# A change to a kernel

A Trainium2 kernel in raw Bass. Each change is traced through the code before it is run; then its result is given, and at the end why.

## The inputs

From the reference program:

~~~python
kernel_name = 'mk_vit_tower_d1_tok_img512_r4_bef040'
~~~

The reference program's inputs, by name, type and shape:

~~~text
x: float32 [128, 3, 224, 224]
L0_tok_W: float32 [128, 2352]
L0_tok_b: float32 [128]
L0_tok_class_token: float32 [1, 128]
L0_tok_pos_embed: float32 [65, 128]
L0_attn_W_ih: float32 [512, 128]
L0_attn_W_hh: float32 [512, 128]
L0_attn_b_ih: float32 [512]
L0_attn_b_hh: float32 [512]
L0_ffn_router_w: float32 [16, 128]
L0_ffn_router_b: float32 [16]
L0_ffn_w1: float32 [16, 512, 128]
L0_ffn_b1: float32 [16, 512]
L0_ffn_w2: float32 [16, 128, 512]
L0_ffn_b2: float32 [16, 128]
~~~

## The kernel

This version passes the check below. Parts that the changes do not touch are left out, as marked.

~~~python
from contextlib import ExitStack
import numpy as np
import concourse.bass as bass
from concourse import mybir
P = 128
B, C, IMG, GRID, HID = 128, 3, 224, 8, 128
PATCH = IMG // GRID
IN_D = C * PATCH * PATCH
T = GRID * GRID + 1
KC = IN_D // P
KREST = IN_D - KC * P
KBIAS = 64
KS = 9
E, FF = 16, 512
FC = FF // P
TOKENS = T * B
HALVES = 2
ROWS = HALVES * P
CAP = TOKENS + ROWS
TILES_B = (2 * TOKENS - E) // ROWS + E
# ... lines 21 to 31 stand in the diff
PACK, SEND = 7, 14
NO_TOKEN = 1 << 20
CT = 5
C_ID, C_TRI, C_ONE, C_IOTA, C_EBASE, C_TOK, C_BSC, C_POW, C_J = np.cumsum([0, P, P, P, U * E, E, T, 4, 1]).tolist()
C_END = C_J + TILES_B
def constants():
    c = np.zeros((P, C_END), np.float32)
    c[:, C_ID:C_TRI] = np.eye(P)
    c[:, C_TRI:C_ONE] = np.triu(np.ones((P, P)), 1)
# ... lines 41 to 47 stand in the diff
    return c
class At:
    def __init__(self, reg, at, width):
        self.reg, self.at, self.width = reg, at, width
    def __add__(self, k):
        return At(self.reg, self.at + k, self.width)
    def __sub__(self, k):
        return self + -k
    def within(self, low, high):
        return self.reg is not None or low <= self.at <= high
    def val(self):
        return self.at if self.reg is None else self.reg * self.width + self.at
    def mod(self, m):
        assert self.width % m == 0 or self.reg is None
        return self.at % m
    def div(self, m):
        assert self.width % m == 0 or self.reg is None
        return self.at // m if self.reg is None else self.reg * (self.width // m) + self.at // m
def tower(nc, x, w, w_rest, cls, pos, w_ih, w_hh, b_ih, b_hh, rw, rb, we, b1, b2, const, out):
    F32, F16, I32 = mybir.dt.float32, mybir.dt.float16, mybir.dt.int32
    ALU, ACT, AX = mybir.AluOpType, mybir.ActivationFunctionType, mybir.AxisListType
    ctx = ExitStack()
    with ctx:
        def sb(name, shape, dt=F32):
            return ctx.enter_context(nc.sbuf_tensor(name, shape, dt))
        def sem(name):
            return ctx.enter_context(nc.semaphore(name))
        sent = nc.dram_tensor("sent", [E * CAP + ROWS, ROW], F32, kind="Internal").ap()
        back = nc.dram_tensor("back", [2 * TOKENS, HID], F32, kind="Internal").ap()
        cst = sb("cst", [P, C_END])
        ident16 = sb("ident16", [P, P], F16)
        tri16 = sb("tri16", [P, P], F16)
        ones16 = sb("ones16", [P, P], F16)
# ... lines 81 to 88 left out
        wih = sb("wih", [HID, 4, HID])
        whh = sb("whh", [HID, 4, HID])
        lbias = sb("lbias", [HID, 3, 4])
        rws = sb("rws", [HID, E])
        rbs = sb("rbs", [P, U, E])
        ex_hi = sb("ex_hi", [P, E, 2, FF], F16)
        ex_lo = sb("ex_lo", [P, E, 2, FF], F16)
        ex_raw = sb("ex_raw", [P, 4, PIECE])
        b1s = sb("b1s", [P, E * FC])
        b2r = sb("b2r", [P, 4, HID])
        h0 = sb("h0", [P, 4, HID])
        stats = sb("stats", [P, 2, 6])
        mv = sb("mv", [P, 2, 2])
# ... lines 102 to 108 stand in the diff
        cb = sb("cb", [HID, B])
        tc = sb("tc", [HID, B])
        h2 = sb("h2", [HID, 2, B])
        h1 = sb("h1", [P, T, HID])
        yn = sb("yn", [P, NY, HID])
        ynT = sb("ynT", [HID, 2, B])
        pay = sb("pay", [P, NY, ROW])
        lg = sb("lg", [P, U, E])
        pr = sb("pr", [P, U, E])
        pr2 = sb("pr2", [P, U, E])
        cand = sb("cand", [P, U, E])
        oh = sb("oh", [P, 2, U, E])
        mask16 = sb("mask16", [P, U, E], F16)
# ... lines 122 to 128 stand in the diff
        slot_own = sb("slot_own", [P, 2, U], I32)
        tabs = sb("tabs", [P, 12, E])
        tabi = sb("tabi", [1, 2, TILES_B], I32)
        padi = sb("padi", [1, E], I32)
        pad = sb("pad", [P, HALVES, ROW])
# ... lines 134 to 138 left out
        xt = [part(HALVES * ROW).rearrange("p (a w) -> p a w", a=HALVES) for _ in range(4)]
# ... lines 140 to 143 left out
        xTs = [part(ROWS).bitcast(F16) for _ in range(2)]
# ... lines 145 to 149 left out
        bank = [ctx.enter_context(nc.psum_tensor(f"bank{i}", [P, 512], F32)) for i in range(8)]
        ps_tok = bank[0:2]
        ps_gate = bank[2:4]
        ps_T, ps_h, ps_logit, ps_rank = bank[4:8]
        ps_down = bank[0:2]
        ps_in = [b[:, 0:ROWS].bitcast(F16) for b in bank[6:8]]
        def ps_up(n, c):
            b = bank[2 + 2 * n.mod(2) + c // 2]
            return b[:, c % 2 * ROWS:(c % 2 + 1) * ROWS]
        const_in = sem("const_in")
        w_in = sem("w_in")
        ones_in = sem("ones_in")
        setup_act = sem("setup_act")
        setup_dve = sem("setup_dve")
        setup_pool = sem("setup_pool")
        x_in = [sem(f"x_in{i}") for i in range(NX)]
        pos_in = [sem(f"pos_in{i}") for i in range(NPOS)]
# ... lines 167 to 173 stand in the diff
        yn_done = sem("yn_done")
        pay_hi, pay_lo = sem("pay_hi"), sem("pay_lo")
# ... lines 176 to 182 stand in the diff
        pads_sp, pads_act = sem("pads_sp"), sem("pads_act")
        xt_in = [sem(f"xt_in{i}") for i in range(4)]
        b2_in = [sem(f"b2_in{i}") for i in range(4)]
# ... lines 186 to 192 stand in the diff
        out_done = sem("out_done")
        N_CONST = 9
        R_EXP, R_MASK, R = 3, 18, 25
        LAST_SLOT = T - 1 + 6
        def slots(eng, step, width, first, start, high, last):
            bodies = (high + 1 - start) // width
            for n in range(first, start):
                step(At(None, n, width))
            with eng.Fori(0, bodies) as i:
                for n in range(start, start + width):
                    step(At(i, n, width))
            for n in range(start + bodies * width, last + 1):
                step(At(None, n, width))
        def slots_a(eng, step, start, high, last=LAST_SLOT):
# ... lines 207 to 218 stand in the diff
            there = [k for k, t in ((0, n + 2), (1, n - 1)) if t.within(0, T - 1)]
            return slice(there[0], there[-1] + 1) if there else None
        def normed(n):
            return (n + 3).val()
        def wait_alone(eng, s, v):
            v = v if isinstance(v, int) else eng.snap(v)
            eng.wait_ge(const_in, 16 * N_CONST)
# ... lines 226 to 231 stand in the diff
        @block.sync
        def _(sp):
            for dst, src in ((cst[:, :], const),
                             (wih[:, :, :], w_ih), (whh[:, :, :], w_hh), (lbias[:, 0, :], b_ih),
                             (lbias[:, 1, :], b_hh), (rws[:, :], rw),
                             (rbs[:, :, :], rb.partition_broadcast(P)), (h0[:, 3, :], cls.partition_broadcast(P)),
                             (b1s[:, :], b1)):
                sp.dma_start(dst, src).then_inc(const_in, 16)
            def step(n):
                t = n + 6
                if t.within(1, T - 1):
                    if t.reg is None and t.at == 1:
                        sp.wait_ge(setup_dve, 1)
                    if t.reg is not None or t.at > NX:
                        sp.wait_ge(tok_done, (t - NX).val())
                        sp.wait_ge(lo_done, (t - NX).val())
# ... lines 248 to 255 left out
                if t.within(0, T - 1):
                    if t.reg is not None or t.at >= NPOS:
                        through(sp, h0_done, t - NPOS)
                    sp.dma_start(posr[:, t.mod(NPOS), :],
                                 pos[bass.ds(t.val(), 1), :].rearrange("a h -> (a h)").partition_broadcast(P)
                                 ).then_inc(pos_in[t.mod(NPOS)], 16)
                if n.within(0, PIECES - 1):
                    if n.reg is not None or n.at >= 4:
                        through(sp, ex_lo_done, n - 4)
                    sp.dma_start(ex_raw[:, n.mod(4), :], we[:, bass.ds(n.val() * PIECE, PIECE)]
                                 ).then_inc(ex_in[n.mod(4)], 16)
            slots_a(sp, step, 4, T - 7)
            sp.wait_ge(plan_done, 1)
# ... lines 269 to 275 stand in the diff
                j = n + 3
                if j.within(0, TILES_B - 1):
                    if j.reg is not None or j.at >= 4:
                        through(sp, in_ps, j - 4)
                        through(sp, dst_b, j - 4)
                    row = sp.value_load(tabi[0:1, 1, bass.ds(j.val(), 1)], min_val=0, max_val=E * CAP)
                    sp.dma_start(xt[j.mod(4)], rows_of(sent, row)).then_inc(xt_in[j.mod(4)], 16)
                j = n + 1
                if j.within(0, TILES_B - 1):
                    if j.reg is not None or j.at >= 4:
                        through(sp, y_done, j - 4)
                    e = sp.value_load(tabi[0:1, 0, bass.ds(j.val(), 1)], min_val=0, max_val=E - 1)
                    sp.dma_start(b2r[:, j.mod(4), :],
                                 b2[bass.ds(e, 1), :].rearrange("a h -> (a h)").partition_broadcast(P)
                                 ).then_inc(b2_in[j.mod(4)], 16)
            slots_b(sp, step_b, 3, TILES_B - 4)
            for q in range(4):
                sp.wait_ge(y_out[q], 16 * HALVES * len(range(q, TILES_B, 4)))
            steps = T // CT
            def load(m):
                q = m % NX
                if m >= NX:
# ... lines 298 to 305 stand in the diff
                sp.wait_ge(add_b, (m + 1) * CT)
                sp.dma_start(out[:, m * CT:(m + 1) * CT, :], h1[:, m * CT:(m + 1) * CT, :]).then_inc(out_done, 16)
                if m + NX < steps:
                    load(m + NX)
            sp.wait_ge(out_done, 16 * steps)
        @block.scalar
        def _(act):
# ... lines 313 to 315 left out
            act.activation(whi[:, :, :], ws[:, 0:KS, :], ACT.Copy, scale=W_SCALE)
            act.activation(ws[:, KS:KC, :], ws[:, KS:KC, :], ACT.Copy, scale=W_SCALE)
            act.activation(ws[0:KBIAS + 1, KC, :], ws[0:KBIAS + 1, KC, :], ACT.Copy,
                           scale=W_SCALE).then_inc(setup_act, 1)
            act.wait_ge(const_in, 16 * N_CONST)
# ... lines 321 to 334 stand in the diff
                    through(act, yT_ps, t)
                    if t.reg is not None or t.at >= 2:
                        through(act, logit_ps, t - 2)
                    act.activation(ynT[:, t.mod(2), :], ps_T[:, P:2 * P], ACT.Copy).then_inc(yT_done, 1)
                t = n + 4
                split = t.within(1, T - 1)
                if split:
                    q, r = (t - 1).mod(NX), (t - 1).mod(2)
                    patches_in(act, t)
                    if t.reg is not None or t.at > 2:
                        act.wait_ge(tok_done, (t - 2).val())
                    act.activation(xhi[r][:, 0:KS // 2, :], xraw[q][:, 0:KS // 2, :], ACT.Copy)
                if n.within(0, T - 1):
                    through(act, c_done, n)
                    act.activation(tc[:, :], c2[:, :], ACT.Tanh, scale=0.5).then_inc(tc_done, 1)
                at = group_at(n)
                if at:
                    g, t0, m = at
                    act.wait_ge(r_dve, g.val() * R + R_EXP)
                    act.activation(pr[:, 0:m, :], lg[:, 0:m, :], ACT.Exp).then_inc(r_exp, 1)
                if split:
                    act.activation(xhi[r][:, KS // 2:KS, :], xraw[q][:, KS // 2:KS, :], ACT.Copy).then_inc(hi_done, 1)
                t = n + 2
                if t.within(0, T - 1):
# ... lines 359 to 372 stand in the diff
                row = act.value_load(padi[0:1, e:e + 1], min_val=0, max_val=E * CAP - ROWS)
                act.dma_start(rows_of(sent, row), pad[:, :, :]).then_inc(pads_act, 16)
            def step_b(n):
                j = n + 1
                if j.within(0, TILES_B - 1):
                    through(act, in_ps, j)
                    if j.reg is not None or j.at >= 2:
                        through(act, up_ps, j - 2)
                    act.activation(xTs[j.mod(2)], ps_in[j.mod(2)], ACT.Copy).then_inc(in_done, 1)
                if n.within(0, TILES_B - 1):
                    e = act.value_load(tabi[0:1, 0, bass.ds(n.val(), 1)], min_val=0, max_val=E - 1)
# ... lines 384 to 386 left out
                    for c in range(FC):
                        last = act.activation(hf[n.mod(2)][:, c * ROWS:(c + 1) * ROWS], ps_up(n, c), ACT.Gelu,
                                              bias=b1s[:, bass.ds(e * FC + c, 1)], scale=1.0 / E_SCALE)
                    last.then_inc(gelu_done, 1)
            slots_b(act, step_b, 2, TILES_B - 2)
        @block.vector
        def _(dve):
# ... lines 394 to 397 left out
            dve.memset(c2[:, :], 0.0).then_inc(setup_dve, 1)
            dve.memset(slot[:, :, :], 0)
            dve.memset(h2[:, 1, :], 0.0)
            dve.wait_ge(setup_act, 1)
            dve.scalar_tensor_tensor(wlo[:, :, :].rearrange("p a b -> p (a b)"),
                                     ws[:, 0:KS, :].rearrange("p a b -> p (a b)"), W_SCALE,
                                     whi[:, :, :].rearrange("p a b -> p (a b)"), ALU.mult,
# ... lines 405 to 418 stand in the diff
                    src0 = h0[:, t0.mod(4), :]
                    dve.wait_ge(pos_in[t0.mod(NPOS)], (t0.div(NPOS) + 1) * 16)
                    if t0.reg is None and t0.at == 0:
                        dve.tensor_tensor(src0, h0[:, 3, :], posr[:, 0, :], ALU.mult).then_inc(h0_done, 1)
                    else:
                        dve.wait_ge(tok_done, t0.val())
                        dve.scalar_tensor_tensor(src0, ps_tok[t0.mod(2)][:, 0:HID], 1.0 / W_SCALE,
                                                 posr[:, t0.mod(NPOS), :], ALU.mult, ALU.mult).then_inc(h0_done, 1)
                if post:
                    through(dve, h_ps, t1)
                    src1 = h1[:, bass.ds(t1.val(), 1), :].rearrange("p a h -> p (a h)")
                    dve.scalar_tensor_tensor(src1, ps_h[:, 0:P], 0.5, h0[:, t1.mod(4), :], ALU.mult,
                                             ALU.add).then_inc(h1_done, 1)
                if pre:
                    wait_alone(dve, h0_done, (t0 + 1).val())
# ... lines 434 to 437 left out
                if pre:
                    wait_alone(dve, st1, (t0 + 1).val())
# ... lines 440 to 444 left out
                if both:
                    ins.then_inc(moments, 1)
                    dve.wait_ge(moments, normed(n))
                    dve.tensor_scalar(veps[:, both], mv[:, both, 1], EPS, None, ALU.add).then_inc(veps_done, 1)
                if n.within(0, T - 1):
                    through(dve, gates_done, n)
                    dve.scalar_tensor_tensor(ca[:, :], gate[:, 1, :], 1.0, c2[:, :], ALU.add,
                                             ALU.mult).then_inc(ca_done, 1)
                    dve.scalar_tensor_tensor(cb[:, :], gate[:, 0, :], 1.0, gate[:, 2, :], ALU.add,
                                             ALU.mult).then_inc(cb_done, 1)
                    through(dve, cb_done, n)
                    through(dve, ca_done, n)
                    dve.scalar_tensor_tensor(c2[:, :], ca[:, :], 0.5, cb[:, :], ALU.mult, ALU.add).then_inc(c_done, 1)
# ... lines 458 to 471 left out
                if n.within(0, T - 1):
                    through(dve, tc_done, n)
                    dve.scalar_tensor_tensor(h2[:, n.mod(2), :], gate[:, 3, :], 1.0, tc[:, :], ALU.add,
                                             ALU.mult).then_inc(h_done, 1)
                t = n + 4
                if t.within(1, T - 1):
                    q, r = (t - 1).mod(NX), (t - 1).mod(2)
                    dve.wait_ge(hi_done, t.val())
                    dve.tensor_tensor(xlo[r][:, :, :], xraw[q][:, 0:KS, :], xhi[r][:, :, :],
                                      ALU.subtract).then_inc(lo_done, 1)
                for k, route in enumerate((route_softmax, route_first_mask, route_second_mask, route_slots)):
                    if group_at(n - k):
                        route(*group_at(n - k))
            class Group:
                def __init__(self, g, t0, m, count):
                    self.g, self.m, self.count = g, m, count
                    self.L, self.Q, self.Q2, self.K, self.iota = (
                        a[:, 0:m, :] for a in (lg, pr, pr2, cand, cst[:, C_IOTA:C_EBASE].rearrange(
# ... lines 490 to 496 stand in the diff
                def seen(self):
                    dve.wait_ge(r_dve, self.g.val() * R + self.count)
                def wide(self, row):
                    return row.unsqueeze(2).to_broadcast([P, self.m, E])
                def find(self, k, q):
                    self.by(dve.tensor_reduce(self.most[k], q, AX.X, ALU.max))
                    self.seen()
                    self.by(dve.tensor_tensor(self.L, q, self.wide(self.most[k]), ALU.is_lt))
                    self.seen()
                    self.by(dve.scalar_tensor_tensor(lines(self.K), lines(self.L), float(E), lines(self.iota),
# ... lines 507 to 514 left out
            def route_logits(g, t0, m):
                dve.wait_ge(logit_ps, (t0 + m).val())
                if g.reg is not None or g.at >= 1:
                    dve.wait_ge(r_dve, g.val() * R)
                dve.tensor_tensor(lg[:, 0:m, :], ps_logit[:, 0:m * E].rearrange("p (t e) -> p t e", e=E),
                                  rbs[:, 0:m, :], ALU.add).then_inc(r_dve, 1)
# ... lines 521 to 548 left out
            def route_second_mask(g, t0, m):
                r = Group(g, t0, m, R_EXP + 12)
                r.seen()
                r.mask(1)
                r.by(dve.tensor_tensor(mask16[:, 0:m, :], r.OH[0], r.OH[1], ALU.add))
                assert r.count == R_MASK
            def route_slots(g, t0, m):
                r = Group(g, t0, m, R_MASK)
                dve.wait_ge(r_rank, (g + 1).val())
# ... lines 558 to 564 stand in the diff
                r.by(dve.tensor_reduce(slotf[:, 0, 0:m], r.K, AX.X, ALU.add))
                r.by(dve.tensor_reduce(slotf[:, 1, 0:m], r.Q2, AX.X, ALU.add))
                r.seen()
                if g.reg is not None or g.at >= 1:
                    dve.wait_ge(ids_done, g.val())
                r.by(dve.tensor_copy(slot[:, :, 0:m], slotf[:, :, 0:m]))
                assert r.count == R
            slots_a(dve, step, 1 + NY, T - 5)
            done = [0]
            def by(ins):
                ins.then_inc(plan, 1)
# ... lines 576 to 582 stand in the diff
            seen()
            by(dve.memset(pad[:, :, HID:HID + 1].bitcast(I32), NO_TOKEN))
            whole = [tabs[:, k, :].bitcast(I32) for k in (1, 2)]
            by(dve.tensor_scalar(whole[0], tabs[:, 0, :], float(ROWS - 1), None, ALU.add))
            seen()
            by(dve.tensor_scalar(whole[1], whole[0], ROWS.bit_length() - 1, ROWS.bit_length() - 1, ALU.logical_shift_right, ALU.logical_shift_left))
            seen()
            by(dve.tensor_copy(tabs[:, 3, :], whole[1]))
# ... lines 591 to 616 left out
            dve.tensor_scalar(tabi[:, 1, :], tabj[0:1, 1, :], float(E * CAP), None, ALU.min).then_inc(plan_done, 1)
            def step_b(n):
                if n.within(0, TILES_B - 1):
                    q = n.mod(4)
                    dve.wait_ge(xt_in[q], (n.div(4) + 1) * 16)
                    if n.reg is not None or n.at >= 4:
                        dve.wait_ge(y_out[q], n.div(4) * 16 * HALVES)
                    dve.tensor_scalar(dsto[q], xt[q][:, :, HID + 1], tabj[:, 0, bass.ds(n.val(), 1)],
                                      float(TOKENS), ALU.not_equal, ALU.mult).then_inc(dst_a, 1)
                j = n - 2
                if j.within(0, TILES_B - 1):
                    q = j.mod(4)
                    through(dve, down_ps, j)
                    dve.wait_ge(b2_in[q], (j.div(4) + 1) * 16)
                    dve.scalar_tensor_tensor(yo[q], ps_down[j.mod(2)][:, 0:HALVES * HID].rearrange(
                                                 "p (a h) -> p a h", a=HALVES), 1.0 / E_SCALE,
                                             b2r[:, q, :].unsqueeze(1).to_broadcast([P, HALVES, HID]), ALU.mult,
                                             ALU.add).then_inc(y_done, 1)
                if n.within(0, TILES_B - 1):
# ... lines 636 to 640 left out
                    dve.tensor_tensor(hlo[n.mod(4)], hf[n.mod(2)], hhi[n.mod(4)], ALU.subtract).then_inc(hlo_done, 1)
            slots_b(dve, step_b, 6, TILES_B - 1)
            for m in range(T // CT):
                q = m % NX
                dve.wait_ge(bk_in[q], 32 * (m // NX + 1))
                for k, s in ((0, add_a), (1, add_b)):
                    for i in range(CT):
                        t = m * CT + i
                        if k == 1:
                            dve.wait_ge(add_a, t + 1)
                        dve.scalar_tensor_tensor(h1[:, t, :], bk[q][:, k * CT + i, :], gates[:, k, t:t + 1],
                                                 h1[:, t, :], ALU.mult, ALU.add).then_inc(s, 1)
        @block.gpsimd
        def _(pool):
            pool.wait_ge(const_in, 16 * N_CONST)
            def step(n):
# ... lines 657 to 670 stand in the diff
                    pool.tensor_tensor(rstd[:, both], veps[:, both],
                                       cst[:, C_POW:C_POW + 1].to_broadcast([P, both.stop - both.start]),
                                       ALU.pow).then_inc(rstd_done, 1)
# ... lines 674 to 690 stand in the diff
                    flat_hi = ex_hi[:, :, :, :].rearrange("p e m f -> p (e m f)")
                    flat_lo = ex_lo[:, :, :, :].rearrange("p e m f -> p (e m f)")
                    here = bass.ds(piece.val() * PIECE, PIECE)
                    pool.tensor_tensor(flat_lo[:, here], ex_raw[:, piece.mod(4), :], flat_hi[:, here],
                                       ALU.subtract).then_inc(ex_lo_done, 1)
                if sends:
                    for k in range(2):
# ... lines 698 to 711 stand in the diff
                j = n - 2
                sends = j.within(0, TILES_B - 1)
                if sends:
                    through(pool, dst_b, j)
                    through(pool, y_done, j)
                if n.within(0, TILES_B - 1):
                    through(pool, dst_a, n)
                    q = n.mod(4)
                    pool.tensor_tensor(dsti[q], dsto[q], xt[q][:, :, HID].bitcast(I32), ALU.add).then_inc(dst_b, 1)
                if sends:
                    q = j.mod(4)
                    for k in range(HALVES):
                        pool.indirect_dma_start(back, bass.IndirectOffsetOnAxis(ap=dsti[q][:, k:k + 1], axis=0),
                                                yo[q][:, k, :], None, bounds_check=2 * TOKENS - 1,
                                                oob_is_err=False).then_inc(y_out[q], 16)
            pool.wait_ge(plan_done, 1)
            slots_b(pool, step_b, 6, TILES_B - 1)
# ... lines 729 to 735 stand in the diff
                for c in range(a, b):
                    if c < KS:
                        parts = [(l[r][:, c, :], w_[:, c, :]) for l, w_ in ((xhi, whi), (xhi, wlo), (xlo, whi))]
                    else:
                        rows = slice(0, P if c < KC else KBIAS + 1)
                        parts = [(xraw[q][rows, c, :], ws[rows, c, :])]
                    for k, (l, w_) in enumerate(parts):
                        last = pe.matmul(bank_of, l, w_, start=(c == KS and k == 0), stop=(c == KS - 1 and k == 2))
                return last
            def step(n):
                if n.within(0, T - 1):
                    if n.reg is not None or n.at >= 1:
                        through(pe, h_done, n - 1)
                    for g in range(4):
                        last = pe.matmul(ps_gate[n.mod(2)][:, g * B:(g + 1) * B], whh[:, g, :],
                                         h2[:, (n - 1).mod(2), :], start=False, stop=True, skip_group_check=True)
                    last.then_inc(gates_ps, 1)
                t = n - 1
                if t.within(0, T - 1):
                    through(pe, h_done, t)
                    if t.reg is not None or t.at >= 1:
                        through(pe, h1_done, t - 1)
                    pe.transpose(ps_h[:, 0:P], h2[:, t.mod(2), :], ident).then_inc(h_ps, 1)
                t = n - 2
# ... lines 760 to 789 stand in the diff
                if proj:
                    patches_in(pe, t)
                    if t.reg is not None or t.at > 2:
                        through(pe, h0_done, t - 2)
# ... lines 794 to 798 left out
                if t.within(0, T - 1):
                    through(pe, xn_done, t)
                    if t.reg is not None or t.at >= 4:
                        through(pe, yT_done, t - 4)
                    pe.transpose(ps_T[:, 0:P], xn[:, t.mod(2), :], ident).then_inc(xT_ps, 1)
# ... lines 804 to 816 stand in the diff
            pe.wait_ge(plan_done, 1)
            pe.wait_ge(ex_lo_done, PIECES)
            pe.wait_ge(gates_done, T)
            pe.wait_ge(yT_done, T)
            expert = [pe.alloc_register(f"expert{i}") for i in range(4)]
            def step_b(n):
# ... lines 823 to 854 stand in the diff
                            for a in range(HALVES):
                                h = h_[j.mod(4)][:, c * ROWS + a * P:c * ROWS + (a + 1) * P]
                                last = pe.matmul(ps_down[j.mod(2)][:, a * HID:(a + 1) * HID], h, w2,
# ... lines 858 to 863 stand in the diff
    from concourse.bass_utils import run_bass_kernel_spmd as run
    a = {k: np.asarray(v) for k, v in inputs.items()}
    def whole(v):
        return np.ascontiguousarray(v)
    x = a["x"].reshape(B, C, GRID, PATCH, GRID, PATCH).transpose(2, 4, 1, 3, 5, 0)
    w = a["L0_tok_W"].T
    w1 = a["L0_ffn_w1"].transpose(2, 0, 1)
    w2 = a["L0_ffn_w2"].reshape(E, HID, FC, P).transpose(3, 0, 2, 1)
    arrays = {
        "x": whole(x).reshape((T - 1) * IN_D, B),
# ... lines 874 to 896 left out
~~~

## The check

Each version is built for the chip and then run in the instruction-level simulator with its race detector on. The run must end, and the outputs must be finite and agree with the reference within bounds. A version can fail by a data race, a semaphore race, a deadlock, NaN or inf, wrong values, a read of memory that it has not written, or a refusal by the build. The simulator fills memory that was never written with NaN and refuses most reads of bytes that still belong to an earlier tile. The race detector takes semaphore waits and drains, with what follows from them, as order. Queue order serves between TensorE's matmuls and transposes, except in the row-tile case below; on another engine it does not order a compute instruction's write after an earlier compute instruction's read, whatever the distance. It also counts as data races, when nothing orders them, two engines on one PSUM bank and 32-partition quadrant, reads included; two matmuls from different row tiles of one tiling mode into one bank and quadrant; and two Pool instructions in which different Q7 cores both read or both write the same 16 partitions, the cores being counted from each operand's start partition. A wait on an engine's compute instruction covers its earlier compute instructions. Most reads of SBUF or PSUM bytes last written under another tensor's name are refused, padding included.

## Change 1, to the kernel above

~~~diff
--- before.py
+++ after.py
@@ -21,11 +21,14 @@
 ROW = HID + 2
 EPS = 1e-5
 W_SCALE = 1024.0
+G_SCALE = 256.0
 E_SCALE = 256.0
 PIECE = 256
 PIECES = E * 2 * FF // PIECE
 U = 8
-UB = 4
+U_END = 4
+GROUPS = 1 + (T - 1 - 2 * U_END) // U + 2
+UB = 8
 NX = 4
 NPOS = 4
 NY = 8
@@ -41,7 +44,7 @@
     c[:, C_ONE:C_IOTA] = 1.0
     c[:, C_IOTA:C_EBASE] = np.tile(np.arange(E), U)
     c[:, C_EBASE:C_TOK] = np.arange(E) * CAP
-    c[:, C_TOK:C_BSC] = np.arange(P)[:, None] + P * np.arange(T)
+    c[:, C_TOK:C_BSC] = T * np.arange(P)[:, None] + np.arange(T)
     c[:, C_POW] = -0.5
     c[:, C_BSC:C_POW] = [0.5, 0.5, 1.0, 0.5]
     c[:, C_J:] = ROWS * np.arange(TILES_B)
@@ -102,7 +105,10 @@
         veps = sb("veps", [P, 2])
         rstd = sb("rstd", [P, 2])
         xn = sb("xn", [P, 2, HID])
-        xnT = sb("xnT", [HID, 2, B])
+        xT_hi = sb("xT_hi", [HID, 2, B], F16)
+        xT_lo = sb("xT_lo", [HID, 2, B], F16)
+        wih_hi = sb("wih_hi", [HID, 4, HID], F16)
+        wih_lo = sb("wih_lo", [HID, 4, HID], F16)
         gate = sb("gate", [HID, 4, B])
         c2 = sb("c2", [HID, B])
         ca = sb("ca", [HID, B])
@@ -122,7 +128,7 @@
         rank = sb("rank", [P, U, E])
         red = sb("red", [P, 8, U])
         gates = sb("gates", [P, 2, T])
-        first = sb("first", [P, T])
+        tag = sb("tag", [P, T, 2])
         count = sb("count", [P, E])
         slotf = sb("slotf", [P, 2, U])
         slot = sb("slot", [P, 2, U], I32)
@@ -167,7 +173,7 @@
         hi_done, lo_done, tok_done = sem("hi_done"), sem("lo_done"), sem("tok_done")
         h0_done, xn_done = sem("h0_done"), sem("xn_done")
         st1, st2, moments, veps_done, rstd_done = (sem(s) for s in ("st1", "st2", "moments", "veps_done", "rstd_done"))
-        xT_ps, xT_done = sem("xT_ps"), sem("xT_done")
+        xT_ps, xT_hi_done, xT_lo_done = sem("xT_ps"), sem("xT_hi_done"), sem("xT_lo_done")
         gates_ps, gates_done = sem("gates_ps"), sem("gates_done")
         ca_done, cb_done, c_done, tc_done, h_done = sem("ca_done"), sem("cb_done"), sem("c_done"), sem("tc_done"), sem("h_done")
         h_ps, h1_done = sem("h_ps"), sem("h1_done")
@@ -176,7 +182,8 @@
         yT_ps, yT_done = sem("yT_ps"), sem("yT_done")
         logit_ps = sem("logit_ps")
         r_dve, r_exp, r_rank = sem("r_dve"), sem("r_exp"), sem("r_rank")
-        slots_done, ids_done, sent_done = sem("slots_done"), sem("ids_done"), sem("sent_done")
+        ids_done = sem("ids_done")
+        sent_done = [sem(f"sent_done{i}") for i in range(NY)]
         ex_in = [sem(f"ex_in{i}") for i in range(4)]
         ex_hi_done, ex_lo_done = sem("ex_hi_done"), sem("ex_lo_done")
         plan, plan_done = sem("plan"), sem("plan_done")
@@ -186,7 +193,7 @@
         in_ps, in_done = sem("in_ps"), sem("in_done")
         up_ps, gelu_done, hhi_done, hlo_done = sem("up_ps"), sem("gelu_done"), sem("hhi_done"), sem("hlo_done")
         down_ps, y_done = sem("down_ps"), sem("y_done")
-        dst_p, dst_a, dst_b = sem("dst_p"), sem("dst_a"), sem("dst_b")
+        tagged, dst_a, dst_b = sem("tagged"), sem("dst_a"), sem("dst_b")
         y_out = [sem(f"y_out{i}") for i in range(4)]
         bk_in = [sem(f"bk_in{i}") for i in range(NX)]
         add_a, add_b = sem("add_a"), sem("add_b")
@@ -207,12 +214,23 @@
             slots(eng, step, U, -5, start, high, last)
         def slots_b(eng, step, start, high):
             slots(eng, step, UB, -3, start, high, TILES_B + 2)
+        END = GROUPS - 2
+        T_END = T - 2 * U_END
         def group_at(n):
             if n.reg is None and n.at == 3:
                 return At(None, 0, 1), At(None, 0, U), 1
+            if n.reg is None and n.at in (T_END + U_END + 2, T - 1 + 3):
+                k = (n.at - 3) // U_END - (T_END - 1) // U_END - 1
+                return At(None, END + k, 1), At(None, T_END + k * U_END, U), U_END
             if n.at % U == 3 and n.at >= 11:
                 return At(n.reg, n.at // U, 1), n - 10, U
             return None
+        def place(t):
+            if t.reg is None and t.at == 0:
+                return At(None, 0, 1), 0
+            if t.reg is None and t.at >= T_END:
+                return At(None, END + (t.at - T_END) // U_END, 1), (t.at - T_END) % U_END
+            return At(t.reg, (t.at - 1) // U + 1, 1), (t.at - 1) % U
         def through(eng, s, t):
             eng.wait_ge(s, (t + 1).val())
         def norms(n):
@@ -226,6 +244,8 @@
             eng.wait_ge(s, v)
         def rows_of(region, row):
             return region[bass.ds(row, ROWS), :].rearrange("(p a) w -> p a w", a=HALVES)
+        def rows_sent(eng, t):
+            eng.wait_ge(sent_done[t.mod(NY)], (t.div(NY) + 1) * 32)
         def patches_in(eng, t):
             eng.wait_ge(x_in[(t - 1).mod(NX)], ((t - 1).div(NX) + 1) * 32)
         block = ctx.enter_context(nc.Block())
@@ -269,7 +289,8 @@
             for e in range(0, E, 2):
                 row = sp.value_load(padi[0:1, e:e + 1], min_val=0, max_val=E * CAP - ROWS)
                 sp.dma_start(rows_of(sent, row), pad[:, :, :]).then_inc(pads_sp, 16)
-            sp.wait_ge(sent_done, 32 * T)
+            for t in range(T - NY, T):
+                rows_sent(sp, At(None, t, U))
             sp.wait_ge(pads_sp, 16 * E // 2)
             sp.wait_ge(pads_act, 16 * (E // 2 + 1))
             def step_b(n):
@@ -298,8 +319,8 @@
                     sp.wait_ge(add_b, (m - NX + 1) * CT)
                 for k in range(2):
                     sp.dma_start(bk[q][:, k * CT:(k + 1) * CT, :],
-                                 back[k * TOKENS + m * CT * P:k * TOKENS + (m + 1) * CT * P, :].rearrange(
-                                     "(t b) h -> b t h", b=P)).then_inc(bk_in[q], 16)
+                                 back[k * TOKENS:(k + 1) * TOKENS, :].rearrange("(b t) h -> b t h", t=T)
+                                 [:, m * CT:(m + 1) * CT, :]).then_inc(bk_in[q], 16)
             for m in range(NX):
                 load(m)
             for m in range(steps):
@@ -321,14 +342,16 @@
             act.activation(ident16[:, :], cst[:, C_ID:C_TRI], ACT.Copy)
             act.activation(tri16[:, :], cst[:, C_TRI:C_ONE], ACT.Copy)
             act.activation(ones16[:, :], cst[:, C_ONE:C_IOTA], ACT.Copy)
-            act.activation(whh[:, :, :], whh[:, :, :], ACT.Copy, scale=0.5).then_inc(setup_act, 1)
-            act.wait_ge(setup_dve, 4)
+            act.activation(whh[:, :, :], whh[:, :, :], ACT.Copy, scale=0.5 * G_SCALE)
+            act.activation(wih_hi[:, :, :], wih[:, :, :], ACT.Copy, scale=G_SCALE).then_inc(setup_act, 1)
+            act.wait_ge(setup_dve, 5)
             def step(n):
                 if n.within(0, T - 1):
                     through(act, gates_ps, n)
                     for g in range(4):
                         last = act.activation(gate[:, g, :], ps_gate[n.mod(2)][:, g * B:(g + 1) * B], ACT.Tanh,
-                                              bias=lbias[:, 2, g:g + 1], scale=1.0 if g == 2 else 0.5)
+                                              bias=lbias[:, 2, g:g + 1],
+                                              scale=(1.0 if g == 2 else 0.5) / G_SCALE)
                     last.then_inc(gates_done, 1)
                 t = n - 2
                 if t.within(0, T - 1):
@@ -359,14 +382,22 @@
                     through(act, xT_ps, t)
                     if t.reg is not None or t.at >= 2:
                         through(act, gates_ps, t - 2)
-                    act.activation(xnT[:, t.mod(2), :], ps_T[:, 0:P], ACT.Copy).then_inc(xT_done, 1)
+                    act.activation(xT_hi[:, t.mod(2), :], ps_T[:, 0:P], ACT.Copy).then_inc(xT_hi_done, 1)
+                t = n - PACK
+                if t.within(0, T - 1):
+                    if t.reg is not None or t.at >= NY:
+                        rows_sent(act, t - NY)
+                    through(act, yn_done, t)
+                    act.activation(pay[:, t.mod(NY), 0:HID].bitcast(F16)[:, 0:HID], yn[:, t.mod(NY), :],
+                                   ACT.Copy).then_inc(pay_hi, 1)
                 if n.within(0, PIECES - 1):
                     act.wait_ge(ex_in[n.mod(4)], (n.div(4) + 1) * 16)
                     piece = ex_raw[:, n.mod(4), :]
                     flat_hi = ex_hi[:, :, :, :].rearrange("p e m f -> p (e m f)")
                     act.activation(flat_hi[:, bass.ds(n.val() * PIECE, PIECE)], piece, ACT.Copy, scale=E_SCALE)
                     act.activation(piece, piece, ACT.Copy, scale=E_SCALE).then_inc(ex_hi_done, 1)
-            slots_a(act, step, 5, T - 5)
+            slots_a(act, step, U + PACK, T - 5, T - 1 + PACK)
+            act.activation(tc[:, 0:1], tc[:, 0:1], ACT.Gelu)
             act.wait_ge(plan_done, 1)
             act.dma_start(rows_of(sent, E * CAP), pad[:, :, :]).then_inc(pads_act, 16)
             for e in range(1, E, 2):
@@ -405,14 +436,25 @@
                                      ALU.subtract).then_inc(setup_dve, 1)
             dve.wait_ge(const_in, 16 * N_CONST)
             dve.tensor_copy(count[:, :], cst[:, C_EBASE:C_TOK])
+            dve.tensor_copy(tag[:, :, 0].bitcast(I32), cst[:, C_TOK:C_BSC])
             dve.tensor_tensor(lbias[:, 2, :], lbias[:, 0, :], lbias[:, 1, :], ALU.add).then_inc(setup_dve, 1)
             dve.wait_ge(setup_dve, 3)
             dve.tensor_tensor(lbias[:, 2, :], lbias[:, 2, :], cst[:, C_BSC:C_POW], ALU.mult).then_inc(setup_dve, 1)
+            dve.wait_ge(setup_act, 2)
+            dve.scalar_tensor_tensor(wih_lo[:, :, :].rearrange("p a b -> p (a b)"),
+                                     wih[:, :, :].rearrange("p a b -> p (a b)"), G_SCALE,
+                                     wih_hi[:, :, :].rearrange("p a b -> p (a b)"), ALU.mult,
+                                     ALU.subtract).then_inc(setup_dve, 1)
             def scaled(t, k, src, dst, s_out):
                 dve.tensor_scalar(dst, src, mv[:, k, 0:1], rstd[:, k:k + 1], ALU.subtract, ALU.mult).then_inc(s_out, 1)
             def step(n):
                 if group_at(n):
                     route_logits(*group_at(n))
+                t = n + 1
+                if t.within(0, T - 1):
+                    through(dve, xT_hi_done, t)
+                    dve.tensor_tensor(xT_lo[:, t.mod(2), :], ps_T[:, 0:P], xT_hi[:, t.mod(2), :],
+                                      ALU.subtract).then_inc(xT_lo_done, 1)
                 t0, t1 = n + 2, n - 1
                 pre, post = t0.within(0, T - 1), t1.within(0, T - 1)
                 if pre:
@@ -490,7 +532,7 @@
                             "p (t e) -> p t e", e=E)))
                     self.OH = [oh[:, k, 0:m, :] for k in range(2)]
                     self.most = [gates[:, k, bass.ds(t0.val(), m)] for k in range(2)]
-                    self.which = (first[:, bass.ds(t0.val(), m)], red[:, 3, 0:m])
+                    self.which = (tag[:, bass.ds(t0.val(), m), 1], red[:, 3, 0:m])
                 def by(self, ins):
                     ins.then_inc(r_dve, 1)
                     self.count += 1
@@ -558,7 +600,7 @@
                 r.by(dve.tensor_tensor(rank[:, 0:m, :], ps_rank[:, 0:m * E].rearrange("p (t e) -> p t e", e=E),
                                        count[:, :].unsqueeze(1).to_broadcast([P, m, E]), ALU.add))
                 r.seen()
-                r.by(dve.tensor_tensor(count[:, :], count[:, :], ps_rank[:, P:P + E], ALU.add))
+                r.by(dve.tensor_tensor(count[:, :], count[:, :], ps_rank[:, m * E:(m + 1) * E], ALU.add))
                 r.by(dve.tensor_tensor(r.K, rank[:, 0:m, :], r.OH[0], ALU.mult))
                 r.by(dve.tensor_tensor(r.Q2, rank[:, 0:m, :], r.OH[1], ALU.mult))
                 r.seen()
@@ -576,7 +618,7 @@
                 done[0] += 1
             def seen():
                 dve.wait_ge(plan, done[0])
-            dve.wait_ge(r_dve, R * (1 + (T - 1) // U))
+            dve.wait_ge(r_dve, R * GROUPS)
             by(dve.tensor_copy(padi[:, :], count[0:1, :]))
             by(dve.tensor_tensor(tabs[:, 0, :], count[:, :], cst[:, C_EBASE:C_TOK], ALU.subtract))
             by(dve.memset(pad[:, :, :], 0.0))
@@ -657,14 +699,12 @@
                 sent_t = n - SEND
                 sends = sent_t.within(0, T - 1)
                 if sends:
-                    if sent_t.reg is None and sent_t.at == 0:
-                        g, col = At(None, 0, 1), 0
-                    else:
-                        g, col = At(sent_t.reg, (sent_t.at - 1) // U + 1, 1), (sent_t.at - 1) % U
+                    g, col = place(sent_t)
                     if col == 0:
                         pool.wait_ge(r_dve, (g.val() + 1) * R)
-                        if sent_t.reg is not None or sent_t.at >= 1:
-                            pool.wait_ge(sent_done, sent_t.val() * 32)
+                        for k in range(1, NY + 1):
+                            if sent_t.reg is not None or sent_t.at >= k:
+                                rows_sent(pool, sent_t - k)
                 both = norms(n)
                 if both:
                     pool.wait_ge(veps_done, normed(n))
@@ -674,17 +714,12 @@
                 if sends:
                     if col == 0:
                         pool.tensor_copy(slot_own[:, :, :], slot[:, :, :]).then_inc(ids_done, 1)
-                    pool.tensor_copy(pay[:, sent_t.mod(NY), HID + 1:HID + 2],
-                                     first[:, bass.ds(sent_t.val(), 1)]).then_inc(dst_p, 1)
+                    pool.tensor_copy(pay[:, sent_t.mod(NY), HID:ROW].bitcast(I32),
+                                     tag[:, bass.ds(sent_t.val(), 1), :].rearrange("p a w -> p (a w)").bitcast(I32)
+                                     ).then_inc(tagged, 1)
                     pool.wait_ge(ids_done, (g + 1).val())
-                    through(pool, dst_p, sent_t)
+                    through(pool, tagged, sent_t)
                     through(pool, pay_lo, sent_t)
-                t = n - PACK
-                packs = t.within(0, T - 1)
-                if packs:
-                    through(pool, yn_done, t)
-                    if t.reg is not None or t.at >= NY:
-                        pool.wait_ge(sent_done, (t - NY + 1).val() * 32)
                 piece = n - 1
                 if piece.within(0, PIECES - 1):
                     through(pool, ex_hi_done, piece)
@@ -698,14 +733,12 @@
                         pool.indirect_dma_start(
                             sent, bass.IndirectOffsetOnAxis(ap=slot_own[:, k, col:col + 1], axis=0),
                             pay[:, sent_t.mod(NY), :], None, bounds_check=E * CAP - 1, oob_is_err=False
-                        ).then_inc(sent_done, 16)
-                if packs:
-                    q = t.mod(NY)
-                    halves = pay[:, q, 0:HID].bitcast(F16)
-                    pool.tensor_copy(halves[:, 0:HID], yn[:, q, :]).then_inc(pay_hi, 1)
-                    pool.tensor_copy(pay[:, q, HID:HID + 1].bitcast(I32), cst[:, bass.ds(t.val() + C_TOK, 1)])
+                        ).then_inc(sent_done[sent_t.mod(NY)], 16)
+                t = n - PACK
+                if t.within(0, T - 1):
+                    halves = pay[:, t.mod(NY), 0:HID].bitcast(F16)
                     through(pool, pay_hi, t)
-                    pool.tensor_tensor(halves[:, HID:2 * HID], yn[:, q, :], halves[:, 0:HID],
+                    pool.tensor_tensor(halves[:, HID:2 * HID], yn[:, t.mod(NY), :], halves[:, 0:HID],
                                        ALU.subtract).then_inc(pay_lo, 1)
             slots_a(pool, step, SEND + 1, PIECES - 1, T - 1 + SEND)
             def step_b(n):
@@ -729,7 +762,7 @@
         @block.tensor
         def _(pe):
             pe.wait_ge(setup_act, 2)
-            pe.wait_ge(setup_dve, 4)
+            pe.wait_ge(setup_dve, 5)
             ident = cst[:, C_ID:C_TRI]
             def project(t, a, b):
                 bank_of, q, r = ps_tok[t.mod(2)][:, 0:HID], (t - 1).mod(NX), (t - 1).mod(2)
@@ -760,30 +793,28 @@
                 if t.within(0, T - 1):
                     through(pe, yn_done, t)
                     if (t + 3).within(0, T - 1):
-                        through(pe, xT_done, t + 3)
+                        through(pe, xT_lo_done, t + 3)
                     if t.reg is not None or t.at >= 1:
                         through(pe, yT_done, t - 1)
                     pe.transpose(ps_T[:, P:2 * P], yn[:, t.mod(NY), :], ident).then_inc(yT_ps, 1)
                 t = n + 1
                 if t.within(0, T - 1):
-                    through(pe, xT_done, t)
+                    through(pe, xT_lo_done, t)
                     if t.reg is not None or t.at >= 2:
                         through(pe, gates_done, t - 2)
                     for g in range(4):
-                        pe.matmul(ps_gate[t.mod(2)][:, g * B:(g + 1) * B], wih[:, g, :], xnT[:, t.mod(2), :],
-                                  start=(g == 0), stop=False, skip_group_check=True)
+                        for k, (w_, r) in enumerate(((wih_hi, xT_hi), (wih_hi, xT_lo), (wih_lo, xT_hi))):
+                            pe.matmul(ps_gate[t.mod(2)][:, g * B:(g + 1) * B], w_[:, g, :], r[:, t.mod(2), :],
+                                      start=(g == 0 and k == 0), stop=False, skip_group_check=True)
                 at = group_at(n - 3)
                 if at:
                     g, t0, m = at
                     pe.wait_ge(r_dve, g.val() * R + R_MASK)
                     pe.matmul(ps_rank[:, 0:m * E], tri16[:, :], mask16[:, 0:m, :], start=True, stop=False,
                               skip_group_check=True)
-                    for k in range(1, m):
-                        pe.matmul(ps_rank[:, k * E:m * E], ones16[:, :], mask16[:, 0:m - k, :], start=False,
-                                  stop=False, skip_group_check=True)
-                    for k in range(m):
-                        last = pe.matmul(ps_rank[:, P:P + E], ones16[:, :], mask16[:, k, :], start=False,
-                                         stop=True, skip_group_check=True)
+                    for k in range(1, m + 1):
+                        last = pe.matmul(ps_rank[:, k * E:(m + 1) * E], ones16[:, :], mask16[:, 0:m + 1 - k, :],
+                                         start=False, stop=(k == m), skip_group_check=True)
                     last.then_inc(r_rank, 1)
                 t = n + 3
                 proj = t.within(1, T - 1)
@@ -804,13 +835,9 @@
                 t = n - 2
                 if t.within(0, T - 1):
                     through(pe, yT_done, t)
-                    if t.reg is None and t.at == 0:
-                        col = 0
-                    else:
-                        col = (t.at - 1) % U
-                        if col == 0:
-                            g = At(t.reg, (t.at - 1) // U, 1)
-                            pe.wait_ge(r_dve, g.val() * R + 1)
+                    g, col = place(t)
+                    if col == 0 and t.at > 0:
+                        pe.wait_ge(r_dve, (g - 1).val() * R + 1)
                     pe.matmul(ps_logit[:, col * E:(col + 1) * E], ynT[:, t.mod(2), :], rws[:, :], start=True,
                               stop=True).then_inc(logit_ps, 1)
             slots_a(pe, step, 7, T - 4)
@@ -823,32 +850,16 @@
                 j = n + 1
                 if j.within(0, TILES_B - 1):
                     pe.wait_ge(xt_in[j.mod(4)], (j.div(4) + 1) * 16)
-                    if j.reg is not None or j.at >= 2:
-                        through(pe, in_done, j - 2)
                     for a in range(HALVES):
                         parts = xt[j.mod(4)][:, a, 0:HID].bitcast(F16)
                         for k in range(2):
                             last = pe.transpose(ps_in[j.mod(2)][:, k * ROWS + a * P:k * ROWS + (a + 1) * P],
                                                 parts[:, k * P:(k + 1) * P], ident16[:, :])
                     last.then_inc(in_ps, 1)
-                if n.within(0, TILES_B - 1):
-                    pe.reg_load(expert[n.mod(4)], tabi[0:1, 0, bass.ds(n.val(), 1)])
-                    e = pe.snap(expert[n.mod(4)], min_val=0, max_val=E - 1)
-                    through(pe, in_done, n)
-                    if n.reg is not None or n.at >= 2:
-                        through(pe, gelu_done, n - 2)
-                    x_hi, x_lo = xTs[n.mod(2)][:, 0:ROWS], xTs[n.mod(2)][:, ROWS:2 * ROWS]
-                    for c in range(FC):
-                        for k, (w_, r) in enumerate(((ex_hi, x_hi), (ex_hi, x_lo), (ex_lo, x_hi))):
-                            w1 = w_[:, bass.ds(e, 1), 0, c * P:(c + 1) * P].rearrange("p a f -> p (a f)")
-                            last = pe.matmul(ps_up(n, c), w1, r, start=(k == 0), stop=(k == 2))
-                    last.then_inc(up_ps, 1)
                 j = n - 2
                 if j.within(0, TILES_B - 1):
                     e = pe.snap(expert[j.mod(4)], min_val=0, max_val=E - 1)
                     through(pe, hlo_done, j)
-                    if j.reg is not None or j.at >= 2:
-                        through(pe, y_done, j - 2)
                     for c in range(FC):
                         for k, (h_, w_) in enumerate(((hhi, ex_hi), (hlo, ex_hi), (hhi, ex_lo))):
                             w2 = w_[:, bass.ds(e, 1), 1, c * HID:(c + 1) * HID].rearrange("p a f -> p (a f)")
@@ -858,6 +869,16 @@
                                                  start=(c == 0 and k == 0 and a == 0), stop=(c == FC - 1 and k == 2),
                                                  skip_group_check=True)
                     last.then_inc(down_ps, 1)
+                if n.within(0, TILES_B - 1):
+                    pe.reg_load(expert[n.mod(4)], tabi[0:1, 0, bass.ds(n.val(), 1)])
+                    e = pe.snap(expert[n.mod(4)], min_val=0, max_val=E - 1)
+                    through(pe, in_done, n)
+                    x_hi, x_lo = xTs[n.mod(2)][:, 0:ROWS], xTs[n.mod(2)][:, ROWS:2 * ROWS]
+                    for c in range(FC):
+                        for k, (w_, r) in enumerate(((ex_hi, x_hi), (ex_hi, x_lo), (ex_lo, x_hi))):
+                            w1 = w_[:, bass.ds(e, 1), 0, c * P:(c + 1) * P].rearrange("p a f -> p (a f)")
+                            last = pe.matmul(ps_up(n, c), w1, r, start=(k == 0), stop=(k == 2))
+                    last.then_inc(up_ps, 1)
             slots_b(pe, step_b, 4, TILES_B - 2)
 def kernel(**inputs):
     import concourse.bacc as bacc
~~~

### Trace

1. Hunks in order.
 - Constants: `G_SCALE`, `U_END=4`, `GROUPS`, `UB` 4→8; token ids become `T*p + t`.
 - Buffers: `xnT` becomes fp16 `xT_hi`/`xT_lo`; `wih_hi`/`wih_lo` are new; `first` becomes `tag[P,T,2]`.
 - Semaphores: `xT_done` splits into hi/lo, `sent_done` becomes eight, `tagged` replaces `dst_p`.
 - `group_at`/`place`: two short tail groups.
 - SP: send waits, reads of `back`.
 - Scalar: gate scaling, fp16 split, packing, a Gelu after phase A.
 - Vector: `tag` ids, `wih_lo`, `xT_lo`, total-count columns, `R*GROUPS`.
 - Pool: send waits, tag copy; packing reduced to the low half.
 - Tensor: three-part gate matmuls, new rank sums, `place`, reordered `step_b` with three waits gone.

2. Groups. T=65, `T_END`=57, `GROUPS`=1+56//8+2=10, `END`=8. Group 0 is token 0 and groups 1..7 are tokens 1..56 (n=11..59). At n=63, k=15-14-1=0: group 8, tokens 57..60. At n=67, k=16-14-1=1: group 9, tokens 61..64. Vector loops over 9..56 and unrolls the rest, so both have `reg is None`. Group 7 ends at n=62, group 8 takes 63..66, group 9 67..70, which is `LAST_SLOT`. The final wait is 25*10=250, matching.

3. Could the logits of a short group deadlock? At n=63 Vector waits for `logit_ps`≥61, so token 60, issued at PE step 62. PE token 61 (step 63, col 0, g=9) waits for r_dve ≥ 8*25+1, the first instruction of Vector's step 63. No cycle. Token 57 waits for 7*25+1, met at Vector step 59. For the loop, t.at 9 gives g=2, hence 1*25+1, the old number.

4. Rank sums. With m=8, `tri16` writes columns 0:128 with start. Then k=1..8 writes k*16:144 from `mask16[:, 0:9-k]`, so both sides have (9-k)*16 columns. Block j receives masks j-1..0; block 8 receives all eight. Block m is first written with start=False after the bank's bits were cleared, so it overwrites, as the Trainium skill states for PSUM. Vector reads `m*E:(m+1)*E`; for m=1 that is 16:32, the block written. The counts are right.

5. Setup counts. Vector increments `setup_dve` at c2, wlo, lbias, lbias again, and wih_lo: five. Scalar's second `setup_act` follows `wih_hi`, and only afterwards does it wait for 5; Vector waits for 2 before `wih_lo`. No mutual wait. PE waits for both. The `tag` id copy precedes a counted Vector instruction.

6. Gate values. PSUM holds 256 times the pre-activation; `(0.5)/G_SCALE` and `1/G_SCALE` undo it and the bias is untouched. `whh` gets 0.5*256, consistent with h2 being doubled. Only g=0,k=0 starts, so the other regions overwrite and then add. The dropped lo*lo product is about 2^-22 relative.

7. `ps_T` is now read by two engines, with PE writing the other half of that bank. Scalar's `xT_hi(t)` precedes Vector's `xT_lo(t)` by `through(dve, xT_hi_done, t)`. At step n, PE's yT(n-2) waits for `xT_lo_done` of n+1, so no Vector read overlaps. The next x transpose follows the `through(pe, xT_lo_done, t)` for n+1 in the same step and `yT_done` of t-4. (Its own t is on a left-out line; Scalar's `t = n + 2` fits.) Tail: yT(62..64) skip the wait, but xT_lo(64) was waited for at yT(61). Ordered throughout.

8. Two-deep `xT_hi`/`xT_lo`: Scalar waits for `gates_ps` t-2. That token's matmuls had waited for `xT_lo_done`, covering Vector's read of the same slot, and Vector's own write follows `xT_hi_done(t)`, hence that same wait.

9. Packing. Pool lost its `yn_done` and send waits. Is its write over `pay` still ordered after the old DMA? Scalar does `rows_sent(act, t - NY)` and `through(act, yn_done, t)` before `pay_hi`, and Pool waits for `pay_hi` before the low half. The tag copy comes seven Pool steps later, behind that wait. Words: hi 64, lo 64, tags 2, total 130=ROW, all written. Vector's reuse wait for `yn` is left out; `pay_lo` still follows both reads.

10. Could Scalar's send wait close a cycle? At Scalar step t+7 it needs token t-8, sent at Pool step t+6. That step needs Vector step t+6 for veps, Scalar step t+5 for ex_hi and, at col 0, r_dve from Vector step t+5. All are earlier than Scalar step t+7.

11. `sent_done` counts. Two DMAs give 32 per token. For token 57: slot 1, (7+1)*32=256, from tokens 1,9..57. For 64: slot 0, 288 from nine tokens. Pool's first loop body has t-k from 0 to -7; div -1 gives a wait for 0, harmless. At 61 it waits for 60..53, so `slot_own` is free. Successive tokens of one semaphore are separated through Scalar's wait and `pay_hi`.

12. `tag` copy: int32 views on Pool. Even if Pool computes in fp32, ids below 8320 are exact, and the bit patterns of small expert numbers (3.0 is 0x40400000) have few significant bits. Column 1 of a group is complete by `(g+1)*R`. Ids p*65+t match the `(b t)` view of `back`; TOKENS is still the second half's offset.

13. Gelu on `tc[:, 0:1]` after Vector's last read: Scalar has waited for `yn_done(64)` at step 71, later on Vector than h2(64). Ordered, and tc is written.

14. `step_b`, removed waits. `in_done` j-2 = n-1: PE waited for it at step n-1's up block. `gelu_done` n-2: the down block, now earlier in step n, waits for `hlo_done(n-2)`, and hlo subtracts from `hf`, which the gelus write (Vector's wait on that is left out). `y_done` j-2: Vector issues y(j-2) before hlo(j) in step j, so `hlo_done(j)` covers it. Cycle? Vector step j needs down(j-2) at PE step j, which needs hlo(j-2); up(j) comes after down and feeds hlo(j). None.

15. UB=8: TILES_B=80. SP loops 3..74, Scalar 2..73, Vector and Pool 6..77, PE 4..75; all stay inside their guards, and mods 2 and 4 divide 8. `expert[(n-2)%4]` is not reloaded before its use.

16. Space grows by about 2.3 KB per partition; the total cannot be formed. Added semaphores are few.

17. Nothing found fails. The riskiest access is Vector's read of `ps_T` beside PE's write of its other half, closed by `through(pe, xT_lo_done, t + 3)`. Next are the dropped phase B waits, closed by `through(pe, in_done, n)` of the step before and `through(pe, hlo_done, j)`. The forecast is a pass.

Verdict before the run: it passes the check (chance of passing: 84 in 100).

### Result

The version passed the check.

## Why change 1 passed

A near version failed with a semaphore race:

~~~text
SemaphoreRace: Activation (I-1650) waits for semaphore $147 sent_done >= 64, which can be met by Pool (I-4996) (incremented it to 48), Pool (I-4999) (incremented it to 64) and also by Pool (I-5034) (incremented it to 80), Pool (I-5037) (incremented it to 96): on hardware the wait may pass after either.
~~~

From that version to this one:

~~~diff
--- before.py
+++ after.py
@@ -183,5 +183,6 @@
         logit_ps = sem("logit_ps")
         r_dve, r_exp, r_rank = sem("r_dve"), sem("r_exp"), sem("r_rank")
-        slots_done, ids_done, sent_done = sem("slots_done"), sem("ids_done"), sem("sent_done")
+        ids_done = sem("ids_done")
+        sent_done = [sem(f"sent_done{i}") for i in range(NY)]
         ex_in = [sem(f"ex_in{i}") for i in range(4)]
         ex_hi_done, ex_lo_done = sem("ex_hi_done"), sem("ex_lo_done")
@@ -244,4 +245,6 @@
         def rows_of(region, row):
             return region[bass.ds(row, ROWS), :].rearrange("(p a) w -> p a w", a=HALVES)
+        def rows_sent(eng, t):
+            eng.wait_ge(sent_done[t.mod(NY)], (t.div(NY) + 1) * 32)
         def patches_in(eng, t):
             eng.wait_ge(x_in[(t - 1).mod(NX)], ((t - 1).div(NX) + 1) * 32)
@@ -287,5 +290,6 @@
                 row = sp.value_load(padi[0:1, e:e + 1], min_val=0, max_val=E * CAP - ROWS)
                 sp.dma_start(rows_of(sent, row), pad[:, :, :]).then_inc(pads_sp, 16)
-            sp.wait_ge(sent_done, 32 * T)
+            for t in range(T - NY, T):
+                rows_sent(sp, At(None, t, U))
             sp.wait_ge(pads_sp, 16 * E // 2)
             sp.wait_ge(pads_act, 16 * (E // 2 + 1))
@@ -383,5 +387,5 @@
                 if t.within(0, T - 1):
                     if t.reg is not None or t.at >= NY:
-                        act.wait_ge(sent_done, (t - NY + 1).val() * 32)
+                        rows_sent(act, t - NY)
                     through(act, yn_done, t)
                     act.activation(pay[:, t.mod(NY), 0:HID].bitcast(F16)[:, 0:HID], yn[:, t.mod(NY), :],
@@ -699,6 +703,7 @@
                     if col == 0:
                         pool.wait_ge(r_dve, (g.val() + 1) * R)
-                        if sent_t.reg is not None or sent_t.at >= 1:
-                            pool.wait_ge(sent_done, sent_t.val() * 32)
+                        for k in range(1, NY + 1):
+                            if sent_t.reg is not None or sent_t.at >= k:
+                                rows_sent(pool, sent_t - k)
                 both = norms(n)
                 if both:
@@ -729,5 +734,5 @@
                             sent, bass.IndirectOffsetOnAxis(ap=slot_own[:, k, col:col + 1], axis=0),
                             pay[:, sent_t.mod(NY), :], None, bounds_check=E * CAP - 1, oob_is_err=False
-                        ).then_inc(sent_done, 16)
+                        ).then_inc(sent_done[sent_t.mod(NY)], 16)
                 t = n - PACK
                 if t.within(0, T - 1):
~~~

Scalar repacks slot `t.mod(NY)` of `pay` only after token t-8's two sends have landed, while Pool keeps issuing later sends.

In the near version all sends incremented one `sent_done`, and Scalar waited for `(t - NY + 1).val() * 32`. The message's wait for 64 fits t=9 guarding token 1. I-4996 and I-4999, which take the count to 48 and 64, are likely token 1's pair; I-5034 and I-5037, to 80 and 96, token 2's. Token 2 uses another slot, so nothing held it behind Scalar's wait or behind token 1's increments, and its increments could fill the count while token 1's rows were still being read.

Here each slot has its own semaphore: `.then_inc(sent_done[sent_t.mod(NY)], 16)`, awaited through `rows_sent(act, t - NY)`. Token 9's sends are the next increments of `sent_done[1]`. They follow Pool's `through(pool, pay_lo, sent_t)`, hence `pay_hi` for token 9, hence Scalar's own wait. At 64, only tokens 1 and 9 can have counted on slot 1, and token 9 cannot have started before Scalar's wait for 32 passed.

The deciding rule is the message's: a wait must not be satisfiable by increments that are ordered neither after it nor after the increments it counts. The Trainium skill's DMA page gives the same hazard and asks for one semaphore per in-flight slot.

The trace in hindsight. The forecast was right. Step 11 decided it: 256 for token 57 comes from tokens 1, 9, ..., 57 on slot 1, 288 for token 64 from nine tokens on slot 0, and "Successive tokens of one semaphore are separated through Scalar's wait and pay_hi" is the reason the near version lacked. Step 17 nevertheless named `ps_T` as the riskiest access, not the send counts. Steps 7, 9 and 14 touched left-out lines and said so; step 13 also rests on one, since the writer of `yn_done` is not printed. The pass settles those orders, the unformed space total of step 16 and the int32 tag copy of step 12 for the simulator; a chip was not run.

To carry over. When a wait guards one slot of a ring filled or drained by DMAs, check whether DMAs for other slots can be in flight on the same semaphore. With one semaphore per slot, check that the slot's next DMA is ordered after every wait on its previous count, or after the increments which that count takes in.
